# A change to a kernel

A Trainium2 kernel in raw Bass. Each change is traced through the code before it is run; then its result is given, and at the end why.

## The inputs

The reference program's inputs, by name, type and shape:

~~~text
x: float32 [8, 1024, 1024]
ctx_512: float32 [8, 64, 256]
L0_xattn_Wq: float32 [1024, 1024]
L0_xattn_Wkv_expand: float32 [2048, 256]
L0_xattn_Wout: float32 [1024, 1024]
L0_ffn_weight: bfloat16 [1024, 1024]
~~~

## The kernel

This version passes the check below. Parts that the changes do not touch are left out, as marked.

~~~python
from contextlib import ExitStack
import concourse.bass as bass
from concourse import mybir
F32 = mybir.dt.float32
F16 = mybir.dt.float16
BF16 = mybir.dt.bfloat16
U32 = mybir.dt.uint32
ALU = mybir.AluOpType
ACT = mybir.ActivationFunctionType
AX = mybir.AxisListType
ROWS_MAX = bass.bass_isa.ReduceOp.max
P = 128
HD = 64
LN_EPS = 1e-5
E4M3_MAX = 448.0
AMAX_TO = 2.0 ** 13
M_SCALE = 2.0 ** -20
N_SCALE = 2.0 ** -14
XN_SCALE = 2.0 ** 10
# ... lines 20 to 25 stand in the diff
HALF_BIT = 0x00400000
MASKED = -3.0e38
def xattn_ffn_kernel(nc, x, ctx, Wq, Wkv, Wout, Wffn, out):
    B, S, H = x.shape
    SK, L = ctx.shape[1:]
    NH = H // HD
    NP = NH // 2
    CT = H // P
    LT = L // P
    TB = S // P
    T = B * TB
    KEYS = B * SK
    HALF = 512
    assert SK == HD and NP == CT and KEYS == HALF and TB == 8
    x_rows = x.rearrange("b s h -> (b s) h")
    out_rows = out.rearrange("b s h -> (b s) h")
    with ExitStack() as scope:
        def sb(name, shape, dt):
            return scope.enter_context(nc.sbuf_tensor(name, shape, dt))
        def sem(name):
            return scope.enter_context(nc.semaphore(name))
        x1_dram = nc.dram_tensor("x1_scratch", [T * P, H], F32, kind="Internal").ap()
        kv_dram = nc.dram_tensor("kv_scratch", [2, P, 2 * NP, KEYS], F16, kind="Internal").ap()
        wq_stack = sb("wq_stack", [P, NH, H], F16)
        wo_t = sb("wo_t", [P, 2, NP, H], F16)
        m_buf = sb("m_buf", [P, 2, CT, H], F16)
        n_buf = sb("n_buf", [P, 2, NP, H], F16)
# ... lines 53 to 55 left out
        w8_raw = sb("w8_raw", [P, CT, H], BF16)
        tile_space = sb("tile_space", [P, 13, H], F32)
        xa = [tile_space[:, i, :] for i in (0, 1)]
        xr = [tile_space[:, i, :] for i in (2, 3)]
        xn = xa
        x1 = [tile_space[:, i, :] for i in (6, 7)]
        dev = xr
        sub = tile_space[:, 9, :]
        ex = sub
        pr = sub
        def halves(i):
            return tile_space[:, i, :].bitcast(F16).rearrange("p (s n) -> p s n", s=2)
        def blocks(i):
            return tile_space[:, i, :].bitcast(F16).rearrange("p (k r) -> p k r", r=P)
# ... lines 70 to 74 left out
        ident = sb("ident", [P, P], F32)
        ident_bf = sb("ident_bf", [P, P], BF16)
# ... lines 77 to 79 left out
        wout_sums = sb("wout_sums", [P, CT], F32)
# ... lines 81 to 85 left out
        small = sb("small", [P, 16], F32)
# ... lines 87 to 93 left out
        wait_carrier = sb("wait_carrier", [P, 1], F32)
        w_amax = sb("w_amax", [P, CT], F32)
        hmax = sb("hmax", [P, NH], F32)
        hsum = sb("hsum", [P, NH], F32)
        hinv = sb("hinv", [P, NH], F32)
        mean1 = sb("mean1", [P, T], F32)
        var1 = sb("var1", [P, T], F32)
        rstd1 = sb("rstd1", [P, T], F32)
        peak1 = sb("peak1", [P, T], F32)
        quant_ab = sb("quant_ab", [P, 2 * T], F32)
        quant_a, quant_b = quant_ab[:, 0:T], quant_ab[:, T:2 * T]
# ... lines 105 to 114 stand in the diff
        wout_f = flat(n_buf).bitcast(F32).rearrange("p (a c) -> p a c", c=H)
        wkv_f = tile_space[:, 8:12, :].rearrange("p a (b l) -> p (a b) l", l=L)
        ctx_f = tile_space[:, 12, :].rearrange("p (a l) -> p a l", l=L)
        wkv_t = tile_space[:, 4:8, :].rearrange("p (a q) r -> p a (q r)", a=LT)
        ctx_t = tile_space[:, 3, :].rearrange("p (a k) -> p a k", a=LT)
        k_f = wo_t[:, 1].rearrange("p j c -> p (j c)").bitcast(F32).rearrange("p (j k) -> p j k", k=KEYS)
        v_f = w8_raw[:].rearrange("p j c -> p (j c)").bitcast(F32).rearrange("p (j k) -> p j k", k=KEYS)
        k_hi_t, k_lo_t = (tile_space[:, i:i + 2, :].rearrange("p a c -> p (a c)").bitcast(F16)
                          .rearrange("p (j k) -> p j k", k=KEYS) for i in (8, 10))
        v_hi_t, v_lo_t = (flat(n_buf)[:, i:i + 4096].rearrange("p (j k) -> p j k", k=KEYS) for i in (0, 4096))
        wq_nat_hi = wo_t[:, 0]
        wq_nat_lo = [tile_space[:, i, :].bitcast(F16).rearrange("p (j c) -> p j c", c=H)
                     for i in (12, 0, 1, 2)]
        NG = 2 * NP
        EVEN, ODD = slice(0, HD), slice(HD, P)
# ... lines 130 to 146 left out
        dve_step = sem("dve_step")
# ... lines 148 to 171 left out
        s_full = sem("s_full")
# ... lines 173 to 194 left out
        w_amax_rows = sem("w_amax_rows")
        w_amax_turned = sem("w_amax_turned")
        w_scale_made = sem("w_scale_made")
        w_quot = sem("w_quot")
        w_value = sem("w_value")
        w_magnitude = sem("w_magnitude")
        x_amax_rows = sem("x_amax_rows")
        x_amax_turned = sem("x_amax_turned")
        o_half = sem("o_half")
        end_step = sem("end_step")
        w8_ready = sem("w8_ready")
# ... lines 206 to 235 stand in the diff
            return isinstance(tt, int) and tt == n
        QUAD = CT // 2
        grow_ps = [ps_p, ps_x]
        AMAX_AT = {(0, 5): (0, 1), (0, 7): (2, 3), (1, 5): (4, 5), (1, 7): (6, 7)}
        QUANT_AT = {(3 + a // 2, 2 + a % 2 * 2): a for a in range(CT)}
        def uses(b, grown, c):
            return b * CT + grown * QUAD + c // 2
        PASSES = ((0, 0), (0, 1), (1, 0))
        block = scope.enter_context(nc.Block())
        def batch(eng, b, step, unroll=False):
            step(b, 0, 0, b * TB)
# ... lines 247 to 249 left out
            else:
                with eng.Fori(0, 2) as j:
# ... lines 252 to 256 left out
        def _(sp):
# ... lines 258 to 265 left out
            for i in range(4):
                quarter = slice(2 * i, 2 * i + 2)
# ... lines 268 to 270 left out
            for i in range(2):
                half = slice(4 * i, 4 * i + 4)
                sp.dma_start(wout_f[:, half, :], wout_rows[:, half, :]).then_inc(got_wout[i], 16)
            def load_x(to, got, t, e):
                sp.dma_start(to[e], x_rows[bass.ds(t * P, P), :]).then_inc(got[e], 16)
# ... lines 276 to 285 left out
            def move_wq(i):
                pairs = slice(2 * i, 2 * i + 2)
                for src, even_to, odd_to in ((wq_nat_hi[:, pairs, :], EVEN, ODD), (wq_nat_lo[i], ODD, EVEN)):
                    sp.dma_start(wq_heads(0)[even_to, pairs, :], src[EVEN]).then_inc(wq_moved[i], 16)
                    sp.dma_start(wq_heads(1)[odd_to, pairs, :], src[ODD]).then_inc(wq_moved[i], 16)
# ... lines 291 to 322 left out
            def next_k(b):
                sp.wait_ge(grow_full[1], uses(b - 1, 0, CT - 1) + 1)
                if isinstance(b, int):
                    sp.wait_ge(kv_stored, 64)
                load_k(lambda s, e: kv_dram[s, (EVEN, ODD)[e], 0:NP, bass.ds(b * SK, SK)])
            def next_v(b):
                sp.wait_ge(grow_full[1], uses(b - 1, 1, CT - 1) + 1)
                load_v(lambda s, rows: kv_dram[s, rows, NP:NG, bass.ds(b * SK, SK)])
            def step(b, tt, e, t):
                known = isinstance(t, int)
                if not (known and t == 0):
                    sp.wait_ge(x1_ready, t + 1)
                    sp.dma_start(x1_dram[bass.ds((t - 1) * P, P), :], x1[1 - e]).then_inc(x1_stored[1 - e], 16)
                if is_step(tt, 0) and not (known and t >= T - TB):
                    next_k(b + 1)
                if is_step(tt, 5) and not (known and t >= T - TB):
                    next_v(b + 1)
                if not known or t + 2 < T:
                    sp.wait_ge(x_lo, t + 3)
                    if not known or t + 4 < T:
                        load_x(xa, got_xa, t + 4, e)
                    turn_x(t + 2, e)
                if not known or t + 1 < T:
                    sp.wait_ge(p_lo, t + 2)
                    load_x(xr, got_xr, t + 1, 1 - e)
# ... lines 348 to 375 stand in the diff
            sp.wait_ge(kv_stored, 64)
        @block.gpsimd
        def _(pool):
            nc.gpsimd.memset(ident[:], 0.0).then_inc(const_made, 1)
            nc.gpsimd.memset(causal[:], 0.0).then_inc(const_made, 1)
            nc.gpsimd.memset(minus_half[:], -0.5).then_inc(const_made, 1)
            pool.wait_ge(const_made, 3)
            nc.gpsimd.affine_select(out=ident[:], in_=ident[:], compare_op=ALU.not_equal, fill=1.0, base=0,
                                    pattern=[[-1, P]], channel_multiplier=1).then_inc(const_made, 1)
            nc.gpsimd.affine_select(out=causal[:], in_=causal[:], compare_op=ALU.is_ge, fill=MASKED, base=0,
                                    pattern=[[-1, SK]], channel_multiplier=1).then_inc(const_made, 1)
            pool.wait_ge(const_made, 5)
            nc.gpsimd.tensor_copy(ident_bf[:], ident[:]).then_inc(const_made, 1)
            nc.gpsimd.memset(flat(v_diag), 0.0).then_inc(diag_zeroed, 1)
# ... lines 390 to 397 left out
            with pool.Fori(0, T // 2) as j:
                inverse_deviation(2 * j, 0)
                inverse_deviation(2 * j + 1, 1)
            old, new = slice(0, T - TB), slice(T - TB, T)
# ... lines 402 to 405 left out
            with pool.Fori(0, T // X2) as q:
                for i in range(X2):
                    pool.wait_ge(y_ready, q * X2 + i + 1)
                    nc.gpsimd.tensor_tensor(x2[i], x2[i], y_t[i % 2], ALU.add).then_inc(sum_ready, 1)
        @block.tensor
        def _(pe):
# ... lines 412 to 421 left out
            for lt in range(LT):
                for a in range(KEYS // P):
                    mm = nc.tensor.transpose(to[:, (lt * 4 + a) * P:(lt * 4 + a + 1) * P],
                                             ctx_f[:, a, lt * P:(lt + 1) * P], ident[:])
            mm.then_inc(turned, 1)
            def turn_wkv(q):
                pe.wait_ge(got_wkv[q], 16)
                to = next_slot()
                for lt in range(LT):
                    for a in range(4):
                        mm = nc.tensor.transpose(to[:, (lt * 4 + a) * P:(lt * 4 + a + 1) * P],
                                                 wkv_f[:, 4 * q + a, lt * P:(lt + 1) * P], ident[:])
                mm.then_inc(turned, 1)
            def expand(g2):
                to = next_slot()
                for half in range(2):
                    g = 2 * g2 + half
                    for lt in range(LT):
                        mm = nc.tensor.matmul(to[:, half * HALF:(half + 1) * HALF],
# ... lines 441 to 449 left out
            def make_m(ct, n):
                to = grow_ps[ct % 2]
                if not is_step(n, 0):
                    pe.wait_ge(grow_free[ct % 2], n)
                for h in range(NH):
                    cols = to[:, h * SK:(h + 1) * SK]
                    w = wq_stack[:, h, ct * P:(ct + 1) * P]
                    nc.tensor.matmul(cols, w, k_hilo[:, h, :], start=True, stop=False)
                    mm = nc.tensor.matmul(cols, w, k_lohi[:, h, :], start=False, stop=True)
                mm.then_inc(grow_full[ct % 2], 1)
            def make_n(j, n):
                to = grow_ps[j % 2]
                pe.wait_ge(grow_free[j % 2], n)
                for i, (vs, ws) in enumerate(PASSES):
                    for half in range(2):
                        cols = slice(half * HALF, (half + 1) * HALF)
                        mm = nc.tensor.matmul(to[:, cols], v_diag[:, vs, j, :], wo_t[:, ws, j, cols],
                                              start=(i == 0), stop=(i == len(PASSES) - 1))
                mm.then_inc(grow_full[j % 2], 1)
            def split_product(to, left, right, full, weave=lambda c: None, ready=lambda c: None):
                for c in range(CT):
                    ready(c)
                    for i, (ls, rs) in enumerate(PASSES):
                        for half in range(2):
                            cols = slice(half * HALF, (half + 1) * HALF)
                            mm = nc.tensor.matmul(to[:, cols], left[:, ls, c * P:(c + 1) * P], right[:, rs, c, cols],
                                                  start=(c == 0 and i == 0),
                                                  stop=(c == CT - 1 and i == len(PASSES) - 1))
                    if c == CT - 1:
                        mm.then_inc(full, 1)
                    weave(c + 1)
            def turn(to, tile, full, by=ident):
                for c in range(CT):
                    mm = nc.tensor.transpose(to[:, c * P:(c + 1) * P], tile[:, c * P:(c + 1) * P], by[:])
                mm.then_inc(full, 1)
            def turn_w8(a):
# ... lines 486 to 488 left out
                turn(w8_ps[a % 2], w8_raw[:, a, :], w8_full, ident_bf)
            def step(b, tt, e, t):
                known = isinstance(t, int)
                last = known and t >= T - TB
                n_here = is_step(tt, 0)
                if n_here:
                    pe.wait_ge(got_v, 64 * b + 64)
                if not known or t + 1 < T:
                    m_last = is_step(tt, TB - 1)
                    pe.wait_ge(x_turned, 16 * t + 32)
                    pe.wait_ge(s_read, t + 1)
                    def between(c):
                        if n_here and c < CT:
# ... lines 502 to 505 left out
                    between(0)
                    split_product(ps_s, xt_buf[1 - e], m_buf, s_full, between, m_chunk)
                if last and tt >= 1:
                    turn_w8(tt - 1)
                if b == 2 and is_step(tt, 5):
                    pe.wait_ge(w_amax_rows, 1)
                    nc.tensor.transpose(ps_x[:, 0:P], w_spread, ident[:]).then_inc(w_amax_turned, 1)
                pe.wait_ge(p_turned, 16 * t + 16)
                pe.wait_ge(x1_ready, t + 1)
                if is_step(tt, TB - 2) and not last:
# ... lines 516 to 522 left out
                    split_product(ps_o, pt_buf[e], n_buf, o_full, next_m)
                elif known and t == T - 1:
                    for half in range(2):
                        cols = slice(half * HALF, (half + 1) * HALF)
                        for c in range(CT):
                            for i, (ls, rs) in enumerate(PASSES):
                                mm = nc.tensor.matmul(ps_o[:, cols], pt_buf[e][:, ls, c * P:(c + 1) * P],
                                                      n_buf[:, rs, c, cols], start=(c == 0 and i == 0),
                                                      stop=(c == CT - 1 and i == len(PASSES) - 1))
                        mm.then_inc((o_half, o_full)[half], 1)
                else:
# ... lines 534 to 536 left out
                    split_product(ps_o, pt_buf[e], n_buf, o_full, ready=n_chunk)
            def turn_wout(j):
                if j >= 2:
                    pe.wait_ge(wt_free, j - 1)
                to = (ps_s, ps_o)[j % 2]
                for a in range(CT):
                    mm = nc.tensor.transpose(to[:, a * P:(a + 1) * P], wout_f[:, a, j * P:(j + 1) * P], ident[:])
# ... lines 544 to 551 left out
            for c in range(CT):
                make_m(c, c // 2)
                if c == 1:
                    pe.wait_ge(wout_sum, CT)
                if c >= 1:
                    turn_wout(c)
            pe.wait_ge(wt_free, NP - 1)
            for k in range(2):
                pe.wait_ge(grow_free[k], QUAD)
            pe.wait_ge(x_turned, 16)
            split_product(ps_s, xt_buf[0], m_buf, s_full)
# ... lines 563 to 601 stand in the diff
                act.wait_ge(turned, n + 1)
                nc.scalar.activation(to, slots0[n % 4][:].rearrange("p (a k) -> p a k", a=2),
                                     ACT.Copy).then_inc(turned_read, 1)
            def split_wq_hi(i):
                pairs = slice(2 * i, 2 * i + 2)
                nc.scalar.activation(wq_nat_hi[:, pairs, :], wq_f[:, pairs, :], ACT.Copy,
                                     scale=to_f16[:, 0:1]).then_inc(wq_hi, 1)
            def copy_wkv(n, q):
                copy_out(n, wkv_t[:, :, q * HALF:(q + 1) * HALF])
            def copy_kv(n, to, g2):
                copy_out(n, to[:, 2 * g2:2 * g2 + 2, :])
# ... lines 613 to 625 left out
            for i in range(2):
                part = slice(4 * i, 4 * i + 4)
                nc.scalar.activation(k_hi_t[:, part, :], k_f[:, part, :], ACT.Copy, scale=to_f16[:, 1:2]).then_inc(k_hi, 1)
# ... lines 629 to 631 left out
            for a in range(CT):
# ... lines 633 to 636 left out
                nc.scalar.activation(ps_o[:], wout_f[:, a, :], ACT.Abs,
                                     accum_out=wout_sums[:, a:a + 1]).then_inc(wout_sum, 1)
            def take_n(c, n):
                act.wait_ge(grow_full[c % 2], n + 1)
                nc.scalar.activation(n_buf[:, 0, c, :], grow_ps[c % 2][:], ACT.Copy,
                                     scale=N_SCALE).then_inc(grow_hi[c % 2], 1)
            def take_m(c, n):
                act.wait_ge(grow_full[c % 2], n + 1)
                nc.scalar.activation(m_buf[:, 0, c, :], grow_ps[c % 2][:], ACT.Copy,
                                     scale=M_SCALE).then_inc(grow_hi[c % 2], 1)
            def x_high(t, e):
                act.wait_ge(xn_ready, t + 1)
                if not is_step(t, 0):
                    act.wait_ge(x_turned, 16 * t)
                nc.scalar.activation(x_rows2[:, 0, :], xn[e], ACT.Copy, scale=XN_SCALE).then_inc(x_hi, 1)
            def p_high(t):
                act.wait_ge(p_ready, t + 1)
                if not is_step(t, 0):
                    act.wait_ge(p_turned, 16 * t)
                nc.scalar.activation(p_rows2[:, 0, :], pr, ACT.Copy, scale=P_SCALE).then_inc(p_hi, 1)
            def exponentials(t):
                act.wait_ge(s_read, t + 1)
                nc.scalar.activation(ex, sub, ACT.Exp, scale=score_scale[:]).then_inc(exp_done, 1)
            def deviations(t, e):
                act.wait_ge(mean_ready, t + 1)
                nc.scalar.activation(dev[e], x1[e], ACT.Abs, bias=neg_mean[e][:]).then_inc(dev_ready, 1)
            def quotients(a, t):
# ... lines 664 to 667 left out
                nc.scalar.activation(sub, w8_raw[:, a, :], ACT.Copy, scale=small[:, 5:6]).then_inc(w_quot, 1)
            def w_magnitudes(a, t):
                act.wait_ge(w_value, a + 1)
                act.wait_ge(p_lo, t + 2)
                nc.scalar.activation(sub, ps_p[:], ACT.Abs, scale=ROUND_UNDER).then_inc(w_magnitude, 1)
            def copy_w8(a):
                act.wait_ge(w8_full, a + 1)
                nc.scalar.activation(w8_t[:, :, a * P:(a + 1) * P], w8_ps[a % 2].rearrange("p (c o) -> p c o", c=CT),
                                     ACT.Copy).then_inc(w8_read, 1)
            def step(b, tt, e, t):
                known = isinstance(t, int)
                last = known and t >= T - TB
                grow_n = lambda c: take_n(c, uses(b, 1, c))
                if is_step(tt, 0):
# ... lines 682 to 687 left out
                if is_step(tt, 0):
# ... lines 689 to 691 left out
                if piece is not None:
# ... lines 693 to 695 left out
                if is_step(tt, 0):
                    for c in range(4, CT):
                        grow_n(c)
                if last and tt >= 1:
# ... lines 700 to 702 left out
                grow = is_step(tt, TB - 2) and not last
# ... lines 704 to 709 left out
                if piece is not None:
                    w_magnitudes(piece, t)
                if grow:
                    for c in range(2, CT):
                        grow_m(c)
            def take_wout(j):
                act.wait_ge(wt_full, j + 1)
                nc.scalar.activation(wo_t[:, 0, j, :], (ps_s, ps_o)[j % 2][:], ACT.Copy,
                                     scale=to_f16[:, 2:3]).then_inc(wt_hi, 1)
            act.wait_ge(scales_made, 3)
            for c in range(CT):
                take_m(c, c // 2)
                if c % 2 == 0:
                    act.wait_ge(wq_moved[c // 2], 64)
                take_wout(c)
                if c == 4:
                    x_high(0, 0)
            x_high(1, 1)
            nc.scalar.activation(v_hi_t, v_f, ACT.Copy, scale=to_f16[:, 3:4]).then_inc(v_hi, 1)
            exponentials(0)
            p_high(0)
# ... lines 731 to 777 stand in the diff
            def then(ins):
                steps[0] += 1
                ins.then_inc(dve_step, 1)
                dve.wait_ge(dve_step, steps[0])
            def powers(cols, n):
                dve.wait_ge(amax_done, n)
                then(nc.vector.tensor_scalar(amax4_all[:, cols], amax4_all[:, cols], AMAX_FLOOR, None, ALU.max))
                then(nc.vector.tensor_scalar(amax4_all[:, cols].bitcast(U32), amax4_all[:, cols].bitcast(U32),
                                             EXPONENT_BITS, None, ALU.bitwise_and))
                then(nc.vector.tensor_scalar(from_f16[:, cols], amax4_all[:, cols], 1.0 / AMAX_TO, None, ALU.mult))
                nc.vector.reciprocal(to_f16[:, cols], from_f16[:, cols]).then_inc(scales_made, 1)
                dve.wait_ge(scales_made, n)
            for i in range(4):
                dve.wait_ge(got_wq[i], 16)
                nc.vector.tensor_reduce(small[:, 4 + i:5 + i], wq_f[:, 2 * i:2 * i + 2, :], AX.XY, ALU.max,
                                        apply_absolute_value=True).then_inc(dve_step, 1)
            steps[0] = 4
            dve.wait_ge(dve_step, steps[0])
            nc.vector.tensor_reduce(amax4[:, 0:1], small[:, 4:8], AX.X, ALU.max).then_inc(amax_rows, 1)
            powers(slice(0, 1), 1)
            def split_wq_lo(i):
                pairs = slice(2 * i, 2 * i + 2)
                dve.wait_ge(wq_hi, i + 1)
                nc.vector.scalar_tensor_tensor(out=wq_nat_lo[i], in0=wq_f[:, pairs, :], scalar=to_f16[:, 0:1],
                                               in1=wq_nat_hi[:, pairs, :], op0=ALU.mult,
# ... lines 803 to 807 left out
            powers(slice(1, 2), 2)
            then(nc.vector.tensor_scalar(score_scale[:], from_f16[:, 0:1], from_f16[:, 1:2],
                                         1.0 / (M_SCALE * XN_SCALE * HD ** 0.5), ALU.mult, ALU.mult))
            split_wq_lo(2)
            split_wq_lo(3)
            for i in range(2):
                part = slice(4 * i, 4 * i + 4)
                dve.wait_ge(k_hi, i + 1)
                lo = nc.vector.scalar_tensor_tensor(out=k_lo_t[:, part, :], in0=k_f[:, part, :], scalar=to_f16[:, 1:2],
                                                    in1=k_hi_t[:, part, :], op0=ALU.mult, op1=ALU.subtract)
                lo.then_inc((dve_step, k_split)[i], 1)
# ... lines 819 to 821 left out
            def take_n(c, n):
                dve.wait_ge(grow_hi[c % 2], n + 1)
                nc.vector.scalar_tensor_tensor(out=n_buf[:, 1, c, :], in0=grow_ps[c % 2][:], scalar=N_SCALE,
                                               in1=n_buf[:, 0, c, :], op0=ALU.mult,
                                               op1=ALU.subtract).then_inc(grow_free[c % 2], 1)
            def take_m(c, n):
                dve.wait_ge(grow_hi[c % 2], n + 1)
                nc.vector.scalar_tensor_tensor(out=m_buf[:, 1, c, :], in0=grow_ps[c % 2][:], scalar=M_SCALE,
                                               in1=m_buf[:, 0, c, :], op0=ALU.mult,
                                               op1=ALU.subtract).then_inc(grow_free[c % 2], 1)
            def x_low(t, e):
                dve.wait_ge(x_hi, t + 1)
                nc.vector.scalar_tensor_tensor(out=x_rows2[:, 1, :], in0=xn[e], scalar=XN_SCALE, in1=x_rows2[:, 0, :],
                                               op0=ALU.mult, op1=ALU.subtract).then_inc(x_lo, 1)
            def p_low(t):
                dve.wait_ge(p_hi, t + 1)
                nc.vector.scalar_tensor_tensor(out=p_rows2[:, 1, :], in0=pr, scalar=P_SCALE, in1=p_rows2[:, 0, :],
                                               op0=ALU.mult, op1=ALU.subtract).then_inc(p_lo, 1)
            def variance(t, e):
                dve.wait_ge(got_xa[e], (t - e) * 8 + 16)
                for half in range(2):
                    nc.vector.bn_stats(stats_a[:, half, :], xa[e][:, half * HALF:(half + 1) * HALF]).then_inc(a_stats, 1)
# ... lines 844 to 847 left out
                nc.vector.tensor_scalar(veps[e][:], mv_a[e][:, 1:2], LN_EPS, None, ALU.add).then_inc(var_ready, 1)
            def normalise(t, e):
                dve.wait_ge(rstd_ready, t + 1)
                nc.vector.tensor_scalar(xn[e], xa[e], mv_a[e][:, 0:1], rstd[e][:], ALU.subtract,
                                        ALU.mult).then_inc(xn_ready, 1)
# ... lines 853 to 856 left out
            def mask_scores(t):
                dve.wait_ge(s_full, t + 1)
                nc.vector.tensor_tensor(heads(ps_s[:]), heads(ps_s[:]),
                                        causal[:].unsqueeze(1).to_broadcast([P, NH, SK]), ALU.add).then_inc(masked, 1)
            def maxima(t, masks=None):
                if masks is None:
                    dve.wait_ge(s_full, t + 1)
                else:
                    dve.wait_ge(masked, masks)
                nc.vector.tensor_reduce(hmax[:], heads(ps_s[:]), AX.X, ALU.max).then_inc(max_done, 1)
                dve.wait_ge(max_done, t + 1)
                nc.vector.tensor_tensor(heads(sub), heads(ps_s[:]), across(hmax[:]), ALU.subtract).then_inc(s_read, 1)
            def sums(t):
                dve.wait_ge(exp_done, t + 1)
                nc.vector.tensor_reduce(hsum[:], heads(ex), AX.X, ALU.add).then_inc(sum_done, 1)
            def probabilities(t):
# ... lines 873 to 875 left out
                nc.vector.tensor_tensor(heads(pr), heads(ex), across(hinv[:]), ALU.mult).then_inc(p_ready, 1)
            def residual(t, e, stored=True):
# ... lines 878 to 881 left out
                nc.vector.scalar_tensor_tensor(out=x1[e], in0=ps_o[:], scalar=out_scale[:], in1=xr[e], op0=ALU.mult,
                                               op1=ALU.add).then_inc(x1_ready, 1)
            def statistics(t, e):
                dve.wait_ge(x1_ready, t + 2)
                for half in range(2):
                    nc.vector.bn_stats(stats_b[:, half, :], x1[e][:, half * HALF:(half + 1) * HALF]).then_inc(b_stats, 1)
# ... lines 888 to 891 left out
                nc.vector.tensor_scalar(neg_mean[e][:], mv_b[:, 0:1], -1.0, None, ALU.mult).then_inc(mean_ready, 1)
                nc.vector.tensor_copy(mean1[:, bass.ds(t, 1)], mv_b[:, 0:1]).then_inc(kept, 1)
                nc.vector.tensor_scalar(var1[:, bass.ds(t, 1)], mv_b[:, 1:2], LN_EPS, None, ALU.add).then_inc(kept, 1)
            def peak(t, e):
                dve.wait_ge(dev_ready, t + 1)
                nc.vector.tensor_reduce(peak1[:, bass.ds(t, 1)], dev[e], AX.X, ALU.max).then_inc(x1_done, 1)
            def w_values(a):
                SPLIT16 = 2.0 ** 8 + 1.0
                dve.wait_ge(w_quot, a + 1)
                then(nc.vector.scalar_tensor_tensor(out=ps_x[:], in0=sub, scalar=SPLIT16, in1=sub, op0=ALU.mult,
                                                    op1=ALU.subtract))
                nc.vector.scalar_tensor_tensor(out=ps_p[:], in0=sub, scalar=SPLIT16, in1=ps_x[:], op0=ALU.mult,
                                               op1=ALU.subtract).then_inc(w_value, 1)
            def w_rounded(a):
                dve.wait_ge(w_magnitude, a + 1)
                then(nc.vector.scalar_tensor_tensor(out=ps_x[:], in0=sub, scalar=ROUND_LEAST, in1=ps_p[:],
                                                    op0=ALU.max, op1=ALU.add))
                nc.vector.scalar_tensor_tensor(out=w8_raw[:, a, :], in0=sub, scalar=ROUND_LEAST, in1=ps_x[:],
                                               op0=ALU.max, op1=ALU.subtract).then_inc(w8_ready, 1)
            def step(b, tt, e, t):
                known = isinstance(t, int)
                last = known and t >= T - TB
                ahead = not known or t + 2 < T
                here = is_step(tt, 0)
# ... lines 916 to 925 left out
                if ahead:
# ... lines 927 to 931 left out
                if ahead:
# ... lines 933 to 935 left out
                if ahead:
                    x_low(t + 2, e)
                if here:
                    for c in range(4, CT):
                        grow_n(c)
                piece = QUANT_AT.get((b, tt))
                if piece is not None:
                    w_values(piece)
                if not known or t + 1 < T:
                    if is_step(tt, TB - 1):
# ... lines 946 to 950 left out
                grow = is_step(tt, TB - 2) and not last
# ... lines 952 to 959 left out
                if grow:
                    for c in range(2, CT):
                        grow_m(c)
                if piece is not None:
# ... lines 964 to 968 left out
                if (b, tt) == (2, 0):
                    dve.wait_ge(w_amax_part, CT)
                    then(nc.vector.tensor_reduce(small[:, 0:1], w_amax[:], AX.X, ALU.max))
                    nc.vector.tensor_copy(w_spread, small[:, 0:1].to_broadcast([P, P])).then_inc(w_amax_rows, 1)
                if (b, tt) == (2, 5):
                    dve.wait_ge(w_amax_turned, 1)
                    then(nc.vector.tensor_reduce(small[:, 1:2], ps_x[:, 0:P], AX.X, ALU.max))
                    then(nc.vector.tensor_scalar(small[:, 4:5], small[:, 1:2], 1.0 / E4M3_MAX, 1e-12, ALU.mult, ALU.max))
                    nc.vector.reciprocal(small[:, 5:6], small[:, 4:5]).then_inc(w_scale_made, 1)
                if last:
                    if tt == 1:
                        dve.wait_ge(kept, 2 * (T - TB))
                        nc.vector.tensor_copy(small[:, 15:16], mv_b[:, 0:1]).then_inc(var1_ready, 1)
            def take_wout(j):
                dve.wait_ge(wt_hi, j + 1)
                nc.vector.scalar_tensor_tensor(out=wo_t[:, 1, j, :], in0=(ps_s, ps_o)[j % 2][:], scalar=to_f16[:, 2:3],
                                               in1=wo_t[:, 0, j, :], op0=ALU.mult, op1=ALU.subtract).then_inc(wt_free, 1)
            dve.wait_ge(wout_sum, CT)
            nc.vector.tensor_reduce(amax4[:, 2:3], wout_sums[:], AX.X, ALU.add).then_inc(amax_rows, 1)
            powers(slice(2, 4), 3)
            then(nc.vector.tensor_scalar(out_scale[:], from_f16[:, 2:3], from_f16[:, 3:4],
                                         1.0 / (N_SCALE * P_SCALE), ALU.mult, ALU.mult))
            for c in range(CT):
# ... lines 992 to 1003 left out
            nc.vector.scalar_tensor_tensor(out=v_lo_t, in0=v_f, scalar=to_f16[:, 3:4], in1=v_hi_t, op0=ALU.mult,
# ... lines 1005 to 1014 left out
            edge = small[:, 8:12]
            dve.wait_ge(got_xr[1], (T - 2) * 8 + 16)
            dve.wait_ge(x1_stored[1], (T - 2) * 8)
            for half in range(2):
                cols = slice(half * HALF, (half + 1) * HALF)
                dve.wait_ge((o_half, o_full)[half], (1, T)[half])
                nc.vector.scalar_tensor_tensor(out=x1[1][:, cols], in0=ps_o[:, cols], scalar=out_scale[:],
                                               in1=xr[1][:, cols], op0=ALU.mult,
                                               op1=ALU.add).then_inc((end_step, x1_ready)[half], 1)
                dve.wait_ge((end_step, x1_ready)[half], (1, T + 1)[half])
                nc.vector.bn_stats(stats_b[:, half, :], x1[1][:, cols]).then_inc(b_stats, 1)
                for k, what in enumerate((ALU.max, ALU.min)):
                    nc.vector.tensor_reduce(edge[:, 2 * k + half:2 * k + half + 1], x1[1][:, cols], AX.X,
# ... lines 1028 to 1032 left out
            nc.vector.tensor_scalar(var1[:, T - 1:T], mv_b[:, 1:2], LN_EPS, None, ALU.add).then_inc(var1_ready, 1)
# ... lines 1034 to 1041 left out
            nc.vector.tensor_tensor(peak1[:, T - 1:T], edge[:, 0:1], edge[:, 2:3], ALU.max).then_inc(x1_done, 1)
            dve.wait_ge(rstd1_ready, 2)
            dve.wait_ge(x1_done, T)
            then(nc.vector.tensor_tensor(quant_a[:], peak1[:], rstd1[:], ALU.mult))
            then(nc.vector.tensor_reduce(small[:, 2:3], quant_a[:], AX.X, ALU.max))
            nc.vector.tensor_copy(spread, small[:, 2:3].to_broadcast([P, P])).then_inc(x_amax_rows, 1)
            dve.wait_ge(x_amax_turned, 1)
            then(nc.vector.tensor_reduce(small[:, 3:4], ps_x[:, 0:P], AX.X, ALU.max))
            dve.wait_ge(kept, 2 * T - 1)
            then(nc.vector.tensor_scalar(small[:, 6:7], small[:, 3:4], 1.0 / E4M3_MAX, 1e-12, ALU.mult, ALU.max))
            then(nc.vector.reciprocal(small[:, 7:8], small[:, 6:7]))
            then(nc.vector.tensor_scalar(quant_a[:], rstd1[:], small[:, 7:8], None, ALU.mult))
# ... lines 1054 to 1111 stand in the diff
    import numpy as _np
    import concourse.bacc as _bacc
    from concourse import mybir as _mybir
    from concourse.bass_utils import run_bass_kernel_spmd as _run
    nc = _bacc.Bacc("TRN2", target_bir_lowering=False, num_devices=1)
    arrays, args = {}, []
    for name in _INS:
        a = _np.ascontiguousarray(inputs[name])
        arrays[f"in_{name}_dram"] = a
        args.append(nc.dram_tensor(f"in_{name}_dram", a.shape, _mybir.dt.from_np(a.dtype), kind="ExternalInput").ap())
    for i, (shape, dtype) in enumerate(_OUTS):
# ... lines 1123 to 1127 left out
~~~

## The check

Each version is built for the chip and then run in the instruction-level simulator with its race detector on. The run must end, and the outputs must be finite and agree with the reference within bounds. A version can fail by a data race, a semaphore race, a deadlock, NaN or inf, wrong values, a read of memory that it has not written, or a refusal by the build. The simulator fills memory that was never written with NaN and refuses most reads of bytes that still belong to an earlier tile.

## Change 1, to the kernel above

~~~diff
--- before.py
+++ after.py
@@ -20,6 +20,7 @@
 P_SCALE = 2.0 ** 14
 AMAX_FLOOR = 2.0 ** -40
 ROUND_SHIFT = 2.0 ** 20
+ROUND_UNDER = 2.0 ** 20 - 4.0
 ROUND_UNDER = 2.0 ** 20 - 4.0
 ROUND_LEAST = 1.5 * 2.0 ** 14
 EXPONENT_BITS = 0x7F800000
@@ -105,10 +106,8 @@
         w_spread = quant_ab[:, 0:P]
         spread = tile_space[:, 9, 0:P]
         quant_a20, quant_b20 = ident[:, 0:T], ident[:, T:2 * T]
-        ps_s = scope.enter_context(nc.psum_tensor("ps_s", [P, H], F32))
-        ps_o = scope.enter_context(nc.psum_tensor("ps_o", [P, H], F32))
-        ps_x = scope.enter_context(nc.psum_tensor("ps_x", [P, H], F32))
-        ps_p = scope.enter_context(nc.psum_tensor("ps_p", [P, H], F32))
+        ps_all = scope.enter_context(nc.psum_tensor("ps_all", [P, 4 * H], F32))
+        ps_s, ps_o, ps_x, ps_p = (ps_all[:, i * H:(i + 1) * H] for i in range(4))
         def flat(t):
             return t[:].rearrange("p a b c -> p (a b c)")
         wq_f = flat(m_buf).bitcast(F32).rearrange("p (j c) -> p j c", c=H)
@@ -206,30 +205,30 @@
         w8_full = sem("w8_full")
         w8_read = sem("w8_read")
         quant_ready = sem("quant_ready")
-        g_done = sem("g_done")
         a_done = sem("a_done")
-        got_x1 = [sem(f"got_x1_{i}") for i in range(8)]
+        got_x1 = [sem(f"got_x1_{i}") for i in range(16)]
         u_ready = sem("u_ready")
         v_ready = sem("v_ready")
-        v_odd = sem("v_odd")
         r_ready = sem("r_ready")
         r_full = sem("r_full")
         rt_ready = sem("rt_ready")
         y_full = sem("y_full")
         y_ready = sem("y_ready")
         sum_ready = sem("sum_ready")
-        out_stored = [sem(f"out_stored{i}") for i in range(8)]
+        out_stored = [sem(f"out_stored{i}") for i in range(16)]
         w8_t = wo_t[:, 0].bitcast(BF16)
         w8_ps = [ps_p[:, 0:HALF].bitcast(BF16), ps_x[:, 0:HALF].bitcast(BF16)]
-        X2 = 8
-        x2 = [tile_space[:, i, :] for i in range(X2)]
+        X2 = 16
+        x2_m = flat(m_buf).bitcast(F32).rearrange("p (i h) -> p i h", h=H)
+        x2 = [x2_m[:, i, :] for i in range(8)] + [tile_space[:, i, :] for i in range(8)]
         flat_n = flat(n_buf)
-        v_t, u_t, g_t, a_t = ([flat_n[:, i * 2048:(i + 1) * 2048].bitcast(F32) for i in (k, k + 1)] for k in (0, 2, 4, 6))
+        v_t, a_t = ([flat_n[:, i * 2048:(i + 1) * 2048].bitcast(F32) for i in (k, k + 1)] for k in (0, 2))
         r_t = [tile_space[:, 10, :].bitcast(BF16)[:, i * H:(i + 1) * H] for i in (0, 1)]
         rt_t = [tile_space[:, 11, :].bitcast(BF16)[:, i * H:(i + 1) * H] for i in (0, 1)]
         y_t = [tile_space[:, 12, :].bitcast(BF16)[:, i * H:(i + 1) * H] for i in (0, 1)]
-        r_ps = [ps_x[:, 0:HALF].bitcast(BF16), ps_p[:, 0:HALF].bitcast(BF16)]
-        y_ps = [ps_s, ps_o]
+        y_ps = [ps_all[:, 0:H], ps_all[:, HALF:HALF + H]]
+        r_ps = ps_all[:, 3 * HALF:4 * HALF].bitcast(BF16)
+        u_ps = [ps_x, ps_p]
         slots0 = [ps_s, ps_o, ps_x, ps_p]
         USES0 = 13
         def is_step(tt, n):
@@ -348,28 +347,34 @@
                     turn_p(t + 1, 1 - e)
             for b in range(B):
                 batch(sp, b, step, unroll=(b == B - 1))
+            def load_x1(t, i):
+                sp.dma_start(x2[i], x1_dram[bass.ds(t * P, P), :]).then_inc(got_x1[i], 16)
+            def store_out(t, i):
+                sp.wait_ge(sum_ready, t + 1)
+                sp.dma_start(out_rows[bass.ds(t * P, P), :], x2[i]).then_inc(out_stored[i], 16)
+            def reload(q, i):
+                sp.wait_ge(out_stored[i], q * 16 + 16)
+                load_x1((q + 1) * X2 + i, i)
+            sp.wait_ge(s_full, T)
+            for t in range(4):
+                load_x1(t, t)
             sp.wait_ge(x1_ready, T + 1)
             sp.dma_start(x1_dram[(T - 1) * P:T * P, :], x1[(T - 1) % 2]).then_inc(x1_stored[(T - 1) % 2], 16)
-            def load_x1(t, i):
-                sp.dma_start(x2[i], x1_dram[bass.ds(t * P, P), :]).then_inc(got_x1[i], 16)
-            for t in range(2):
+            for t in range(4, 8):
                 load_x1(t, t)
             for e in range(2):
                 sp.wait_ge(x1_stored[e], 16 * (T // 2))
             sp.wait_ge(x1_done, T)
-            for t in range(2, X2):
+            for t in range(8, X2):
                 load_x1(t, t)
-            def store_out(t, i):
-                sp.wait_ge(sum_ready, t + 1)
-                sp.dma_start(out_rows[bass.ds(t * P, P), :], x2[i]).then_inc(out_stored[i], 16)
+            store_out(0, 0)
             with sp.Fori(0, T // X2 - 1) as q:
-                for i in range(X2):
+                for i in range(1, X2):
                     store_out(q * X2 + i, i)
-                    if i % 2:
-                        for k in (i - 1, i):
-                            sp.wait_ge(out_stored[k], q * 16 + 16)
-                            load_x1((q + 1) * X2 + k, k)
-            for i in range(X2):
+                    reload(q, i - 1)
+                store_out((q + 1) * X2, 0)
+                reload(q, X2 - 1)
+            for i in range(1, X2):
                 store_out(T - X2 + i, i)
             for i in range(X2):
                 sp.wait_ge(out_stored[i], 16 * (T // X2))
@@ -563,39 +568,36 @@
             for b in range(B):
                 batch(pe, b, step, unroll=(b == B - 1))
             turn_w8(CT - 1)
-            def turn_r(t, e, first):
+            def turn_r(t, e, first=False):
                 pe.wait_ge(r_ready, t + 1)
                 if not first:
-                    pe.wait_ge(rt_ready, t - 1)
-                turn(r_ps[e], r_t[e], r_full, ident_bf)
-            def linear(t, e, first, between=lambda: None):
+                    pe.wait_ge(rt_ready, t)
+                turn(r_ps, r_t[e], r_full, ident_bf)
+            def linear(t, e, between=None):
                 pe.wait_ge(rt_ready, t + 1)
-                if not first:
-                    pe.wait_ge(y_ready, t - 1)
-                for c in range(CT):
-                    for half in range(2):
-                        cols = slice(half * HALF, (half + 1) * HALF)
+                for k in range(2):
+                    half = k ^ e
+                    cols = slice(half * HALF, (half + 1) * HALF)
+                    if k == 0 and not (isinstance(t, int) and t < 2):
+                        pe.wait_ge(y_ready, t - 1)
+                    if k == 1 and not is_step(t, 0):
+                        pe.wait_ge(y_ready, t)
+                    for c in range(CT):
                         mm = nc.tensor.matmul(y_ps[e][:, cols], rt_t[e][:, c * P:(c + 1) * P], w8_t[:, c, cols],
                                               start=(c == 0), stop=(c == CT - 1))
-                    if c == CT // 2:
+                    if k == 0 and between is not None:
                         between()
                 mm.then_inc(y_full, 1)
             pe.wait_ge(w8_read, CT)
-            pe.wait_ge(x_amax_rows, 1)
-            nc.tensor.transpose(ps_x[:, 0:P], spread, ident[:]).then_inc(x_amax_turned, 1)
             pe.wait_ge(x1_ready, T + 1)
             turn_r(0, 0, True)
-            linear(0, 0, True, lambda: turn_r(1, 1, True))
-            turn_r(2, 0, False)
-            linear(1, 1, True)
+            for t in range(2):
+                linear(t, t, lambda: turn_r(t + 1, 1 - t))
             with pe.Fori(1, T // 2 - 1) as j:
-                turn_r(2 * j + 1, 1, False)
-                linear(2 * j, 0, False)
-                turn_r(2 * j + 2, 0, False)
-                linear(2 * j + 1, 1, False)
-            turn_r(T - 1, 1, False)
-            linear(T - 2, 0, False)
-            linear(T - 1, 1, False)
+                for e in range(2):
+                    linear(2 * j + e, e, lambda: turn_r(2 * j + e + 1, 1 - e))
+            linear(T - 2, 0, lambda: turn_r(T - 1, 1))
+            linear(T - 1, 1)
         @block.scalar
         def _(act):
             def copy_out(n, to):
@@ -731,47 +733,42 @@
             for b in range(B):
                 batch(act, b, step, unroll=True)
             copy_w8(CT - 1)
-            def values(t, i, e, first):
+            def magnitudes(t, i, e, first=False):
                 act.wait_ge(got_x1[i], (t - i) * (16 // X2) + 16)
                 if not first:
-                    act.wait_ge(g_done, t - 1)
-                nc.scalar.activation(u_t[e], x2[i], ACT.Identity, bias=quant_b20[:, bass.ds(t, 1)],
+                    act.wait_ge(r_ready, t - 1)
+                nc.scalar.activation(u_ps[e], x2[i], ACT.Abs, bias=quant_b20[:, bass.ds(t, 1)],
                                      scale=quant_a20[:, bass.ds(t, 1)]).then_inc(u_ready, 1)
-                if e == 0 and not is_step(t, 0):
-                    if not first:
-                        act.wait_ge(a_done, t - 1)
-                    nc.scalar.activation(v_t[e], x2[i], ACT.Identity, bias=quant_b[:, bass.ds(t, 1)],
-                                         scale=quant_a[:, bass.ds(t, 1)]).then_inc(v_ready, 1)
-            def copy_rt(t, e, first):
-                act.wait_ge(r_full, t + 1)
+            def values(t, i, e, first=False):
                 if not first:
-                    act.wait_ge(y_full, t - 1)
-                nc.scalar.activation(rt_t[e], r_ps[e], ACT.Copy).then_inc(rt_ready, 1)
-            def scaled(t, e, first):
+                    act.wait_ge(a_done, t - 1)
+                nc.scalar.activation(v_t[e], x2[i], ACT.Identity, bias=quant_b[:, bass.ds(t, 1)],
+                                     scale=quant_a[:, bass.ds(t, 1)]).then_inc(v_ready, 1)
+            def scaled(t, e, first=False):
                 act.wait_ge(y_full, t + 1)
                 if not first:
                     act.wait_ge(sum_ready, t - 1)
-                nc.scalar.activation(y_t[e], y_ps[e][:], ACT.Copy, scale=small[:, 8:9]).then_inc(y_ready, 1)
+                nc.scalar.activation(y_t[e], y_ps[e], ACT.Copy, scale=small[:, 8:9]).then_inc(y_ready, 1)
+            AHEAD = 4
             act.wait_ge(quant_ready, 1)
-            for t in range(3):
+            for t in range(AHEAD):
+                magnitudes(t, t, t % 2, t < 2)
                 values(t, t, t % 2, t < 2)
+            def step2(t, i, first=False):
+                ahead = (i + AHEAD) % X2
+                scaled(t, i % 2, first)
+                magnitudes(t + AHEAD, ahead, ahead % 2)
+                values(t + AHEAD, ahead, ahead % 2)
             for t in range(2):
-                copy_rt(t, t, True)
-                values(t + 3, t + 3, (t + 3) % 2, False)
-            def step2(t, i, first=False):
-                e, ahead = i % 2, (i + 5) % X2
-                scaled(t, e, first)
-                copy_rt(t + 2, e, False)
-                values(t + 5, ahead, ahead % 2, False)
-            for t in range(3):
-                step2(t, t, t < 2)
+                step2(t, t, True)
             with act.Fori(0, T // X2 - 1) as q:
-                for i in range(3, 3 + X2):
+                for i in range(2, 2 + X2):
                     step2(q * X2 + i, i % X2)
-            for t in range(T - 5, T):
-                scaled(t, t % 2, False)
-                if t + 2 < T:
-                    copy_rt(t + 2, t % 2, False)
+            for t in range(T - X2 + 2, T):
+                if t + AHEAD < T:
+                    step2(t, t % X2)
+                else:
+                    scaled(t, t % 2)
         @block.vector
         def _(dve):
             steps = [0]
@@ -1054,58 +1051,40 @@
             then(nc.vector.scalar_tensor_tensor(out=quant_b[:], in0=mean1[:], scalar=-1.0, in1=quant_a[:], op0=ALU.mult,
                                                 op1=ALU.mult))
             nc.vector.tensor_scalar(small[:, 8:9], small[:, 6:7], small[:, 4:5], None, ALU.mult).then_inc(dve_step, 1)
-            nc.vector.tensor_scalar(quant_a20, quant_a[:], ROUND_SHIFT, None, ALU.mult).then_inc(dve_step, 1)
+            nc.vector.tensor_scalar(quant_a20, quant_a[:], ROUND_UNDER, None, ALU.mult).then_inc(dve_step, 1)
             steps[0] += 2
             dve.wait_ge(dve_step, steps[0])
-            nc.vector.tensor_scalar(quant_b20, quant_b[:], ROUND_SHIFT, None, ALU.mult).then_inc(quant_ready, 1)
-            def constant_g(t, e, first=False):
-                dve.wait_ge(u_ready, t + 1)
-                if not first:
-                    dve.wait_ge(r_ready, t - 1)
-                nc.vector.tensor_scalar(g_t[e].bitcast(U32), u_t[e].bitcast(U32), EXPONENT_BITS, HALF_BIT,
-                                        ALU.bitwise_and, ALU.bitwise_or).then_inc(g_done, 1)
-            def value_v(t, i, first=False):
-                dve.wait_ge(got_x1[i], (t - i) * (16 // X2) + 16)
-                if not first:
-                    dve.wait_ge(a_done, t - 1)
-                nc.vector.tensor_scalar(v_t[1], x2[i], quant_a[:, bass.ds(t, 1)], quant_b[:, bass.ds(t, 1)], ALU.mult,
-                                        ALU.add).then_inc(v_odd, 1)
+            nc.vector.tensor_scalar(quant_b20, quant_b[:], ROUND_UNDER, None, ALU.mult).then_inc(quant_ready, 1)
+            def shifted(t, e, first=False):
+                dve.wait_ge(v_ready, t + 1)
+                nc.vector.scalar_tensor_tensor(out=a_t[e], in0=u_ps[e], scalar=ROUND_LEAST, in1=v_t[e], op0=ALU.max,
+                                               op1=ALU.add).then_inc(a_done, 1)
             def rounded(t, e, first=False):
                 dve.wait_ge(a_done, t + 1)
                 if not first:
                     dve.wait_ge(r_full, t - 1)
-                nc.vector.scalar_tensor_tensor(out=r_t[e], in0=g_t[e], scalar=ROUND_LEAST, in1=a_t[e], op0=ALU.max,
+                nc.vector.scalar_tensor_tensor(out=r_t[e], in0=u_ps[e], scalar=ROUND_LEAST, in1=a_t[e], op0=ALU.max,
                                                op1=ALU.subtract).then_inc(r_ready, 1)
-            def two_tiles(base, i, before, last=False):
-                t, pairs = base + i, before + i // 2 + 1
-                first = isinstance(t, int) and t == 0
-                dve.wait_ge(g_done, t + 1)
-                dve.wait_ge(v_ready, pairs)
-                nc.vector.scalar_tensor_tensor(out=a_t[0], in0=g_t[0], scalar=ROUND_LEAST, in1=v_t[0], op0=ALU.max,
-                                               op1=ALU.add).then_inc(a_done, 1)
-                if first:
-                    rounded(t, 0, first)
-                value_v(t + 1, i + 1, first)
-                constant_g(t + 1, 1, first)
+            def copy_rt(t, e, first=False):
+                dve.wait_ge(r_full, t + 1)
                 if not first:
-                    rounded(t, 0, first)
-                dve.wait_ge(g_done, t + 2)
-                dve.wait_ge(v_odd, pairs)
-                nc.vector.scalar_tensor_tensor(out=a_t[1], in0=g_t[1], scalar=ROUND_LEAST, in1=v_t[1], op0=ALU.max,
-                                               op1=ALU.add).then_inc(a_done, 1)
-                if not last:
-                    constant_g(t + 2, 0)
-                rounded(t + 1, 1, first)
-            dve.wait_ge(got_x1[0], 16)
-            nc.vector.tensor_scalar(v_t[0], x2[0], quant_a[:, 0:1], quant_b[:, 0:1], ALU.mult, ALU.add).then_inc(v_ready, 1)
-            constant_g(0, 0, True)
-            for i in range(0, X2, 2):
-                two_tiles(0, i, 0)
-            with dve.Fori(1, T // X2 - 1) as q:
-                for i in range(0, X2, 2):
-                    two_tiles(q * X2, i, q * (X2 // 2))
-            for i in range(0, X2, 2):
-                two_tiles(T - X2, i, (T - X2) // 2, last=(i == X2 - 2))
+                    dve.wait_ge(y_full, t - 1)
+                nc.vector.tensor_copy(rt_t[e], r_ps).then_inc(rt_ready, 1)
+            shifted(0, 0)
+            rounded(0, 0, True)
+            copy_rt(0, 0, True)
+            shifted(1, 1)
+            rounded(1, 1, True)
+            def quantise(t, e, first=False):
+                shifted(t + 1, 1 - e)
+                copy_rt(t, e, first)
+                rounded(t + 1, 1 - e)
+            quantise(1, 1, True)
+            with dve.Fori(1, T // 2 - 1) as j:
+                for e in range(2):
+                    quantise(2 * j + e, e)
+            quantise(T - 2, 0)
+            copy_rt(T - 1, 1)
 _INS = ['x', 'ctx_512', 'L0_xattn_Wq', 'L0_xattn_Wkv_expand', 'L0_xattn_Wout', 'L0_ffn_weight']
 _OUTS = [((8, 1024, 1024), 'float32')]
 def kernel(**inputs):
~~~

### Trace

1. The hunks in order.
 - Constants: `ROUND_UNDER` is added a second time, with the same value.
 - PSUM: four tensors become one `ps_all` [P, 4096] F32, with `ps_s, ps_o, ps_x, ps_p` as column slices.
 - Names: `g_done` and `v_odd` go, `got_x1` and `out_stored` grow to 16, X2 becomes 16. `x2` takes `m_buf` (8 tiles) and `tile_space` 0..7. `v_t`/`a_t` move within `n_buf`, and `y_ps`, `r_ps`, `u_ps` are new views.
 - SP tail: loads start in three groups, and stores and reloads are staggered.
 - PE tail: new `turn_r` and `linear`; the wait on `x_amax_rows` and the transpose of `spread` are gone.
 - ACT tail: `magnitudes`, `values`, `scaled`, with AHEAD = 4.
 - DVE tail: `shifted`, `rounded`, `copy_rt`, and scaling by `ROUND_UNDER`.

2. Constants. `ROUND_UNDER = 2.0 ** 20 - 4.0` twice binds the same number. Nothing changes.

3. PSUM space. Per partition, `ps_all` is 4096 * 4 = 16384 bytes, all 8 banks of 2 KiB, the same total as four tensors of 4096 bytes. `ps_s` is banks 0-1, `ps_o` 2-3, `ps_x` 4-5, `ps_p` 6-7. Each matmul output still has 512 columns or fewer and starts where it stays inside one bank, so it fits the one-bank limit. The slices are indexed with `[:]` just as the slice `quant_a[:]` is. This closes.

4. New views. `y_ps[0]` is columns 0:1024, banks 0-1. `y_ps[1]` is columns 512:1536, banks 1-2. `r_ps` is columns 1536:2048, bank 3. `u_ps` is banks 4-5 and 6-7. Is bank 1 overwritten while still unread? In `linear(t, e)`, `half = k ^ e`. For e=0 the order is bank 0, then bank 1; for e=1 half 1 is bank 2 first, then half 0 is bank 1. So bank 1 always comes at k=1, behind `pe.wait_ge(y_ready, t)`, meaning `scaled(t-1)` is complete. At t=1 that value is 1 (tile 0 read). The k=0 bank waits `y_ready >= t - 1`, meaning tile t-2 was read. Each accumulation group owns its bank from start to stop, so `start=(c == 0)` clears no open group. Closed.

5. SP early loads. `x2[0..3]` cover 16 KiB of `m_buf`. The last readers of `m_buf` are the matmuls of `split_product(ps_s, xt_buf[1 - e], m_buf, s_full, ...)`. The initial product plus one per step up to t = T-2 = 62 gives 64 increments, so `sp.wait_ge(s_full, T)` covers every read. Are DRAM tiles 0..3 stored by then? The PE at step t waits `x1_ready, t + 1`, so the last product follows residuals for late tiles. The printed end code waits `x1_stored[1], (T - 2) * 8` before reusing `x1[1]`; the equivalent wait inside `residual` is on left-out lines. That point rests on unseen lines. Tiles 4..7 go to `m_buf` slots 4..7, also after all reads. Tiles 8..15 go to `tile_space` 0..7 after both `x1_stored` waits and `x1_done, T`, so the readers of the x1 rows are past.

6. SP steady loop. q runs 0..2. `store_out(0, 0)` precedes it; then i=1..15 stores tile 16q+i and reloads i-1 on `out_stored >= 16q + 16`. After that tile 16(q+1) is stored from slot 0 and slot 15 is reloaded. For q=2, the reloads bring tiles 48..63. The last loop stores 49..63, tile 48 having been stored within the loop. Every slot ends at 64 = 16 * 4. `got_x1[i]` is awaited as `(t - i) * 1 + 16`: t = i+16 gives 32, correct.

7. PE tail against DVE setup. The old text had `pe.wait_ge(x_amax_rows, 1)` followed by `nc.tensor.transpose(ps_x[:, 0:P], spread, ident[:]).then_inc(x_amax_turned, 1)`. Both carry minus signs, and no plus line anywhere restores either. Is the hunk count consistent with real deletion? The header gives 36 new lines; counting context and plus lines without those two gives 36. They are truly gone. The `pe.wait_ge(x_amax_rows, 1)` printed between lines 583 and 585 of the old kernel is this same removed line.

8. Who waits for it? The DVE code, outside every hunk, still has `nc.vector.tensor_copy(spread, ...).then_inc(x_amax_rows, 1)` and then `dve.wait_ge(x_amax_turned, 1)`, followed by `tensor_reduce(small[:, 3:4], ps_x[:, 0:P], ...)`. Could another instruction increment `x_amax_turned`? The similar transpose at b=2, tt=5 increments `w_amax_turned`, a different semaphore, and reads `w_spread`. The deleted transpose supplied exactly the 1 the wait asks for. A hidden second producer would have let that wait pass before the transpose in the passing code, so none is implied. The semaphore stays at 0.

9. Follow the stall. DVE stops at `x_amax_turned`. `quant_ready` is never incremented, so ACT stops at `act.wait_ge(quant_ready, 1)` after `copy_w8(CT - 1)`. `u_ready`, `v_ready` and `r_ready` stay 0. PE passes `w8_read, CT` and `x1_ready, T + 1`, then stops in `turn_r(0, 0, True)` at `r_ready >= 1`. SP stops in `store_out(0, 0)` at `sum_ready >= 1`, and Pool waits for `y_ready`. The Trainium skill's page on debugging hangs names an unsatisfiable semaphore wait as a kernel-level cause.

10. Does anything go wrong sooner? Before the DVE wait, the changed accesses are only PSUM views at the same bank arrangement and the x1 loads of step 5. No race is shown there. `ident` is overwritten by `quant_a20` only after the stall point.

11. The rest of the tail, briefly. ACT `magnitudes(t)` waits `r_ready >= t - 1`, so `rounded(t-2)` has finished with that `u_ps`. `values(t)` waits `a_done >= t - 1`, so `shifted(t-2)` has read that `v_t`. `shifted` and `rounded` each have one PSUM tensor input, which VectorE permits. `shifted` waits only `v_ready`; ACT issues `magnitudes(t)` before `values(t)`, and the skill calls the ScalarE queue strict FIFO. A checker could want the separate `u_ready` wait, but this code is reached only after the stalled wait. `turn_r(t+1)` waits `rt_ready >= t+1`, protecting the single `r_ps`.

12. Ranking. The missing producer of `x_amax_turned` blocks DVE on every schedule, before any quantised tile exists. The unwaited `u_ready` is only possible and lies behind it. The forecast is a run that never ends.

Verdict before the run: it deadlocks (chance of passing: 2 in 100).

### Result

The version deadlocked.

~~~text
DeadlockException: Deadlock detected!
simulate(): machine quiescent with 39 timeline(s) still parked — deadlock:
  core 0 I-1044: parked on SemWait { wait: SyncWait { sync_type: semaphore, id: 217, ant_name: Some("sum_ready"), wait_mode: sem_ge_imm, wait_value: Some(1), wait_reg: None }, receive_overhead_ns: 0 }
  core 0 I-10901: parked on SemWait { wait: SyncWait { sync_type: semaphore, id: 192, ant_name: Some("quant_ready"), wait_mode: sem_ge_imm, wait_value: Some(1), wait_reg: None }, receive_overhead_ns: 4 }
  core 0 I-14452: parked on SemWait { wait: SyncWait { sync_type: semaphore, id: 186, ant_name: Some("x_amax_turned"), wait_mode: sem_ge_imm, wait_value: Some(1), wait_reg: None }, receive_overhead_ns: 7 }
  core 0 I-1469: parked on SemWait { wait: SyncWait { sync_type: semaphore, id: 216, ant_name: Some("y_ready"), wait_mode: sem_ge_reg, wait_value: None, wait_reg: Some("Pool_tmp_1466") }, receive_overhead_ns: 35 }
  core 0 I-9674: parked on SemWait { wait: SyncWait { sync_type: semaphore, id: 212, ant_name: Some("r_ready"), wait_mode: sem_ge_imm, wait_value: Some(1), wait_reg: None }, receive_overhead_ns: 29 }
[cut]
~~~

## Trying a fix

Steps 7 to 9 found this: `x_amax_turned` (id 186) stays below 1 because change 1 deleted its transpose, and `quant_ready`, `r_ready`, `y_ready` and `sum_ready` park behind it. The repair restores that producer and its `x_amax_rows` wait after `w8_read`, once `ps_x` is free.

~~~diff
--- before.py
+++ after.py
@@ -590,4 +590,6 @@
                 mm.then_inc(y_full, 1)
             pe.wait_ge(w8_read, CT)
+            pe.wait_ge(x_amax_rows, 1)
+            nc.tensor.transpose(ps_x[:, 0:P], spread, ident[:]).then_inc(x_amax_turned, 1)
             pe.wait_ge(x1_ready, T + 1)
             turn_r(0, 0, True)
~~~

The transpose supplies the one count DVE awaits. It runs before `quant_a20` overwrites `ident` and before `magnitudes` writes `ps_x`, and `spread` in block 9 lies outside the new `x2` tiles. The new tail now runs for the first time: its tile counts close at 64, and the main risk is a race report on `u_ps`, since `shifted` waits only on `v_ready`. ACT queue order makes that unlikely. Chance of passing: 87 in 100.

The patched version passed the check.

The run confirms the cause: with the transpose and its wait restored, the program ends and passes; the patched version was not run on a chip. The patch cures the fault. It holds back no later PE work that could have started sooner, since `turn_r(0, 0, True)` needs `r_ready`, which follows `quant_ready`, and that follows `x_amax_turned`. The pair could also stand after `pe.wait_ge(x1_ready, T + 1)`. The duplicate `ROUND_UNDER` and the regrouped loads were not tested alone.

## Why change 1 failed

The deciding rule comes from the code: a wait for a count of 1 needs an increment on some engine. Before the change, the PE transpose supplied both that increment and the data in `ps_x[:, 0:P]` that the next `tensor_reduce` reads, so dropping the wait would leave that data unproduced.

A chip would be harmed too. The Trainium skill's page on debugging hangs lists an unsatisfiable semaphore wait as a kernel-level cause of a hang. The failing version was not run on a chip.

The trace in hindsight. The forecast was right. Steps 7, 8 and 9 decided it, and they hold.

One detail of step 1 is false: it says that `v_t` and `a_t` both move within `n_buf`, but `v_t` keeps k = 0 and only `a_t` moves, from k = 6 to k = 2. This has no bearing on the verdict. Step 5 rested on left-out lines for the stores of the first x1 tiles before they are reloaded, and step 8 inferred the lack of a hidden producer, which the message confirms.

Step 11 left open that `shifted` waits only on `v_ready`, not on `u_ready`. The patched version keeps that code, and the simulator's race detector accepted it. The same pass found no fault in what steps 3 to 6 describe.

To carry over. When a change deletes or rewrites code, list every semaphore whose increment stood in the deleted lines, and look on every engine for surviving waits whose counts the remaining increments no longer reach. Here one deleted transpose carried both the only printed increment and the data that DVE reads next.
